# A change to a kernel

A Trainium2 kernel in raw Bass. Each change is traced through the code before it is run; then its result is given, and at the end why.

## The inputs

The reference program's inputs, by name, type and shape:

~~~text
L0_attn_x: float32 [4, 512, 128]
L0_attn_W_dq: float32 [64, 128]
L0_attn_W_uq: float32 [128, 64]
L0_attn_W_dkv: float32 [64, 128]
L0_attn_W_uk: float32 [128, 64]
L0_attn_W_uv: float32 [128, 64]
L0_attn_W_o: float32 [128, 128]
L0_ffn_router_w: float32 [128, 8]
L0_ffn_w0_kernel: float32 [8, 128, 688]
L0_ffn_w1_kernel: float32 [8, 128, 688]
L0_ffn_wo_kernel: float32 [8, 688, 128]
L1_attn_Wq: float32 [128, 128]
L1_attn_Wk: float32 [128, 128]
L1_attn_Wv: float32 [128, 128]
L1_attn_Wo: float32 [128, 128]
L1_attn_bo: float32 [128]
L1_ffn_Wr1: float32 [128, 32]
L1_ffn_br1: float32 [32]
L1_ffn_Wr2: float32 [32, 8]
L1_ffn_br2: float32 [8]
L1_ffn_Ws1: float32 [128, 512]
L1_ffn_bs1: float32 [512]
L1_ffn_Ws2: float32 [512, 128]
L1_ffn_bs2: float32 [128]
L1_ffn_We1: float32 [8, 128, 512]
L1_ffn_be1: float32 [8, 512]
L1_ffn_We2: float32 [8, 512, 128]
L1_ffn_be2: float32 [8, 128]
~~~

## The kernel

This version passes the check below. Parts that the changes do not touch are left out, as marked.

~~~python
from contextlib import ExitStack
import concourse.bass as bass
from concourse import mybir
F32 = mybir.dt.float32
F32R = mybir.dt.float32r
BF16 = mybir.dt.bfloat16
ALU = mybir.AluOpType
ACT = mybir.ActivationFunctionType
AX = mybir.AxisListType.X
P = 128
BATCH, SEQ, C = 4, 512, 128
TOK = BATCH * SEQ
TILES = TOK // P
# ... lines 14 to 16 left out
G, E = 8, 8
GTOK = TOK // G
CAP = (int(2.0 * GTOK / E) + 3) // 4 * 4
HID0 = 688
HCH = -(-HID0 // P)
HP = 8 * -(-HID0 // (8 * HCH))
HSZ = [min(HP, HID0 - HP * c) for c in range(HCH)]
SLOTS = E * CAP
SPLITS0 = HCH // 2
SPLIT_AT = {HCH - SPLITS0 + k: slice(2 * HP * k, min(2 * HP * (k + 1), HID0)) for k in range(SPLITS0)}
OUT0 = [2, 3, 4, 7]
DOWN0 = [4, 7]
TURN = [2, 4]
RING0 = 4
EP = SLOTS // P
HID1 = 512
ICH = HID1 // P
# ... lines 34 to 40 stand in the diff
HD = C // NH
KVL = 64
QUADS = NH // 4
UNITS = BATCH * QUADS
SCALE = float(HD) ** -0.5
NEG = -1e30
MROW = 3 * HD
MAXIMA = [(r, blocks) for r in range(4) for blocks in ((QT - 2, 0), (QT - 1,), (1,))]
NMAX = len(MAXIMA)
MAX_FIRST = [0, 2, 3, 5, 6, 8, 9, 10]
MAX_SECOND = {0: 1, 2: 4, 4: 7, 7: 11}
WEIGH = [(kt, q, q + (SEQ - P * kt) // 2) for kt in range(QT) for q in (P * kt, P * kt + (SEQ - P * kt) // 2)][:5]
WEIGH_LAST = [(QT - 2, SEQ - P, SEQ), (QT - 1, SEQ - P, SEQ)]
VW = 32
F1_LOADS = 6
EARLY = 4 * SLOTS // HID1
SPLIT_ORDER = [("up", e) for e in range(EARLY)] + [("router", 0)] + [("up", e) for e in range(EARLY, E1)] + \
# ... lines 58 to 66 left out
def constants():
# ... lines 68 to 83 left out
    part("q_lo")[:, 0] = np.where(lane // HD == 1, -1.0, 0.0)
    part("k_lo")[:, 0] = np.where(lane // HD == 2, -1.0, np.where((lane == MROW) | (lane == MROW + 1), 1.0, 0.0))
    part("k_one")[:, 0] = np.where((lane == MROW) | (lane == MROW + 1), 1.0, 0.0)
    return t
class Chain:
    def __init__(self, eng, sem):
        self.eng, self.sem, self.n, self.i, self.per = eng, sem, 0, None, 0
    def step(self, ins):
        self.need(self.mark(ins))
    def mark(self, ins):
        ins.then_inc(self.sem, 1)
        self.n += 1
        return self.n
    def need(self, n):
        self.eng.wait_ge(self.sem, n if self.i is None else self.i * self.per + n)
    def loop(self, i, per):
        self.i, self.per, self.start = i, per, self.n
# ... lines 101 to 104 left out
def program(nc, a, const, out):
    ctx = ExitStack()
    with ctx:
# ... lines 108 to 118 left out
        def const_part(name, rows=P):
            lo, hi = CONST_AT[name]
            return K[0:rows, lo:hi]
        IDENT, IOTA = const_part("ident"), const_part("iota")
# ... lines 123 to 131 left out
        X = sb("X", [P, TILES, C])
# ... lines 133 to 146 left out
        lg, ex, raw, eq, key, m1, rest, m2, place = [te("r_" + n) for n in
                                                   "lg ex raw eq key m1 rest m2 place".split()]
# ... lines 149 to 197 left out
        part, total = eo_f[:, TOK:TOK + 512], eo_f[:, TOK + 512:TOK + 1024]
        wT = eo_f[0:VW, TOK + 1024:TOK + 1024 + TOK // 2].bitcast(BF16)
        awk, at = {}, 0
        for n, rows, cols in (("dq", KVL, C), ("uq", C, KVL), ("dkv", KVL, C), ("uk", C, KVL), ("uv", C, KVL),
                              ("o", C, C), ("q1", C, C), ("k1", C, C), ("v1", C, C), ("o1", C, C),
                              ("uqT", KVL, C), ("woT0", C, C), ("mqT", C, C), ("keffT", KVL, C), ("veff", KVL, C), ("be1_rows", E1 * ICH, P), ("be2_rows", E1, C)):
            awk[n] = eo_f[0:rows, at:at + cols]
# ... lines 205 to 207 left out
        wq_rep = sb("wq_rep", [P, NH, 4, HD])
        wk_rep = sb("wk_rep", [P, NH, 4, HD])
# ... lines 210 to 222 left out
        prod = wide_part(0, 2 * NH * NH * HD).rearrange("p (s x) -> p s x", s=2)
        pvp = wide_part(4, 2 * NH * HD * NH).rearrange("p (s x) -> p s x", s=2)
# ... lines 225 to 228 left out
        vT_t = eo_f[:, 1024:1024 + 4 * C].rearrange("p (s d h) -> p s d h", s=4, d=HD)
        sc_t = eo_f[:, 1536:1536 + 4 * NH * NH].rearrange("p (s q k) -> p s q k", s=4, q=NH)
        pr_t = eo_f[:, 2560:2560 + 4 * NH * NH].rearrange("p (s q k) -> p s q k", s=4, q=NH)
        hmax, hsum, hrec = [sb(n, [P, 4, NH]) for n in ("hmax", "hsum", "hrec")]
        pvs = sb("pvs", [P, 2, NH, HD])
        heads_d = nc.dram_tensor("heads_d", (BATCH, NH, SEQ, HD), F32).ap()
        orec = sb("orec", [P, 16])
        otmp = sb("otmp", [P, 16, HD])
        prepared = [(uqT, KVL, C), (woT0, C, C), (wq_rep[:, :, 0:3, :], C, C), (mqT, C, C), (keffT, KVL, C), (veff, KVL, C),
                    (wk_rep[:, :, 0:3, :], C, C), (wv[:, :], C, C)] + \
                   [(wqkv[:, C * n:C * n + C], C, C) for n in range(3)] + \
                   [(woT1[:, :], C, C), (be1c[:, :, :].rearrange("p e c -> p (e c)"), P, E1 * ICH), (be2c[:, :], P, E1)]
        repeated = (2, 6)
        pairs = [ctx.enter_context(nc.psum_tensor(f"banks{n}", [P, 2, 512], F32)) for n in range(4)]
        B = [pairs[n // 2][:, n % 2, :] for n in range(8)]
        x_in, ident_in, const_in, aw_in, f0_in, f1_in, consts_up, zeros_up, x_out = [
            sem(n) for n in "x_in ident_in const_in aw_in f0_in f1_in consts_up zeros_up x_out".split()]
        vec_self, act_self, pool_self = sem("vec_self"), sem("act_self"), sem("pool_self")
        prep_ps, prep_sb = sem("prep_ps"), sem("prep_sb")
        ln = sems("ln", "var std xn xt_ps xt xl")
        split_h, split_l, d1_in = sem("split_h"), sem("split_l"), sem("d1_in")
        mx0 = sems("mx0", "w_in0 w_in1 wo_in0 wo_in1 wh wl oh ol m1 p1 m1c p2 gates gt cmb ei el hh rest")
        F0 = ("logits shifted ex disp disp_ps up gelu hid down eo eot_ps eot ct_ps ct out x")
# ... lines 252 to 258 stand in the diff
            s["half"] = half
            s["split"] = {3: 0, 5: 1}.get(half)
            s["pass"] = {0: 0, 2: 1}.get(half)
        def projected(n):
            return 2 + n if isinstance(n, int) and n < 6 else 6
        block = ctx.enter_context(nc.Block())
        def head_products(u, slot, q0, q1):
            n = q1 - q0
            q4 = qk_t[:, slot, 0:C].rearrange("p (q d) -> p q d", q=NH)[:, q0:q1, :].unsqueeze(2).to_broadcast([P, n, NH, HD])
            k4 = qk_t[:, slot, C:2 * C].rearrange("p (k d) -> p k d", k=NH).unsqueeze(1).to_broadcast([P, n, NH, HD])
            return prod[:, slot % 2, :].rearrange("p (q k d) -> p q k d", q=NH, k=NH)[:, q0:q1, :, :], q4, k4
        def expert_weights(n):
            which, e = SPLIT_ORDER[n]
            if which == "router":
                return wr1[:, :], wr1_h[:, :], wr1_l[:, :]
            if which == "up":
# ... lines 275 to 283 left out
        def _(sp):
            sp.dma_start(IDENT, const[:, 0:P]).then_inc(ident_in, 16)
# ... lines 286 to 330 left out
            def mixing(s):
                with sp.Fori(0, BATCH) as i:
                    for n in range(4):
                        sp.wait_ge(s["o"], 4 * i + n + 1)
                        sp.dma_start(heads_d[bass.ds(i, 1), :, P * n:P * n + P, :].rearrange("b h p d -> p (b h) d"),
                                     o_all[:, bass.ds(4 * i + n, 1), :].rearrange("p t (h d) -> p (t h) d", h=NH))\
                          .then_inc(s["o_out"], 16)
                    sp.wait_ge(s["o_out"], 64 * i + 64)
                    rows = heads_d[bass.ds(i, 1), :, :, :].rearrange("b h s d -> (b h s d)")
                    sp.dma_start(o_rows[:, bass.ds(4 * i, 4), :], rows.rearrange("(t p c) -> p t c", p=P, c=C))\
                      .then_inc(s["rows"], 16)
# ... lines 342 to 358 left out
        def _(pool):
# ... lines 360 to 365 left out
            def first_low(s):
                pool.wait_ge(mx0["wh"], SPLITS0 * (E * s["pass"] + 1))
                pool.tensor_tensor(w_l[0][:, :, :], w_f[0], w_h[:, :, :].bitcast(F32), ALU.subtract).then_inc(mx0["wl"], SPLITS0)
            def low_parts(s):
                def pair(i, last=False):
                    for n in range(2):
                        e = E * s["pass"] + 2 * i + n
                        for k, (rows, c) in enumerate(((HP, slice(0, HCH - 1)), (HSZ[-1], slice(HCH - 1, HCH)))):
                            pool.wait_ge(mx0["oh"], 2 * e + k + 1)
                            pool.tensor_tensor(wo_l[n][0:rows, c, :], wo_s[n][0:rows, c, :], wo_h[0:rows, n, c, :].bitcast(F32),
                                               ALU.subtract).then_inc(mx0["ol"], 1)
                        if not (last and n == 1):
                            gate(4 * i + 2 * n + 2, 1 - n)
                            for k, hc in enumerate(SPLIT_AT.values()):
                                pool.wait_ge(mx0["wh"], SPLITS0 * (e + 1) + k + 1)
                                pool.tensor_tensor(w_l[1 - n][:, :, hc], w_f[1 - n][:, :, hc], w_h[:, :, hc].bitcast(F32),
                                                   ALU.subtract).then_inc(mx0["wl"], 1)
                def gate(t, half):
                    rows = wide[:, bass.ds(t, 2), :].rearrange("p t (e c) -> p t e c", e=E)
                    dst = cmb[:, 2 * half:2 * half + 2, :].rearrange("p t (e c) -> p t e c", e=E)
                    pool.tensor_tensor(dst, rows, rest[:, bass.ds(t, 2), :].unsqueeze(3).to_broadcast([P, 2, E, CAP]), ALU.mult)\
# ... lines 387 to 392 left out
                pair(E // 2 - 1, last=True)
            def values(s):
                def fill(b, j):
                    pool.tensor_copy(va[j][:, :, :, 0:HD],
                                     vtok[:, bass.ds(4 * b, 4), 4 * HD * j:4 * HD * (j + 1)]
                                     .rearrange("p t (r d) -> p t r d", r=4)).then_inc(s["va"], 1)
                pool.wait_ge(s["v"], 4)
                for j in range(4):
                    ins = pool.memset(va[j][:, :, :, :], 0.0)
                ch.step(ins)
                for j in range(4):
                    pool.memset(va[j][:, :, :, HD:HD + 1], 1.0)
                for j in range(4):
                    fill(0, j)
                with pool.Fori(0, 3) as i:
                    for j in range(4):
                        pool.wait_ge(s["pv"], 4 * i + j + 1)
                        fill(i + 1, j)
            def mixing(s):
# ... lines 412 to 423 stand in the diff
                        pool.wait_ge(s["pv_free"], u - 1)
                    p4 = pr_t[:, j, :, :].unsqueeze(2).to_broadcast([P, NH, HD, NH])
                    v4 = vT_t[:, j, :, :].unsqueeze(1).to_broadcast([P, NH, HD, NH])
                    pool.tensor_tensor(pvp[:, j % 2, :].rearrange("p (q d k) -> p q d k", q=NH, d=HD), p4, v4, ALU.mult)\
                        .then_inc(s["pv"], 1)
                def step(u, j, first=False, last=False):
                    if not last:
# ... lines 431 to 437 stand in the diff
                    step(u, u)
                with pool.Fori(1, BATCH - 1) as i:
                    for n in range(4):
                        step(4 * i + n, n)
                for n in range(4):
                    step(12 + n, n, last=(n == 3))
                weigh(15, 3)
            def bias_row(s):
                pool.wait_ge(ln["xt"], BLOCKS * s["half"] + 1)
                pool.memset(h1[RH:RH + 1, :], 1.0).then_inc(s["ones_row"], 1)
            def split_weights():
                for n in range(SPLITS):
                    full, hi, lo = expert_weights(n)
                    pool.wait_ge(split_h, n + 1)
                    pool.tensor_tensor(lo, full, hi.bitcast(F32), ALU.subtract).then_inc(split_l, 1)
                pool.wait_ge(split_l, SPLITS)
            def mixture1(s):
                bias_row(s)
                for k in range(BLOCKS * ICH):
                    pool.wait_ge(s["silu"], k + 1)
                    pool.tensor_tensor(hid_l[:, k % RING, :], hid_f[:, k % RING, :],
                                       hid_h[:, k % RING, :].bitcast(F32), ALU.subtract).then_inc(s["rest_s"], 1)
                def add(i, e):
# ... lines 461 to 463 left out
                    if e == E - 1 and not (isinstance(i, int) and i == 0):
                        pool.wait_ge(s["out"], i)
                    pool.tensor_tensor(total if e == E - 1 else part, part, wout[:, e % 2, :], ALU.add).then_inc(s["sum"], 1)
                for e in range(1, E):
                    add(0, e)
                with pool.Fori(1, BLOCKS) as i:
                    for e in range(1, E):
                        add(i, e)
# ... lines 472 to 481 left out
        def _(act):
# ... lines 483 to 493 left out
            def high_weights(first, last):
                for n in range(first, last):
# ... lines 496 to 499 left out
            def take(k):
                dst, rows, cols = prepared[k]
                act.wait_ge(prep_ps, k + 1)
                src = B[k % 2][0:rows, 0:cols]
                if k in repeated:
                    src = src.rearrange("p (h d) -> p h d", h=NH).unsqueeze(2).to_broadcast([P, NH, 3, HD])
                act.activation(dst, src, ACT.Copy).then_inc(prep_sb, 1)
            def mixture0(s, first):
                norm(s)
                act.wait_ge(s["shifted"], 1)
                act.activation(ex[:, :, :], lg[:, :, :], ACT.Exp).then_inc(s["ex"], 1)
                act.activation(unused[:, :], IDENT[0:1, 0:1], ACT.Gelu_apprx_tanh)
# ... lines 512 to 530 left out
                def high(c, i, n, first, last):
                    if c < 2:
                        rows, cc = ((HP, slice(0, HCH - 1)), (HSZ[-1], slice(HCH - 1, HCH)))[c]
                        if c == 0:
                            act.wait_ge(mx0[f"wo_in{n}"], 32 * (i + 1) + 16 * E * s["pass"])
                        act.activation(wo_h[0:rows, n, cc, :], wo_s[n][0:rows, cc, :], ACT.Copy).then_inc(mx0["oh"], 1)
                    elif c == 2 and not (first and n == 0):
                        outputs(i if n else i - 1, 1 - n)
                    elif c in SPLIT_AT and not (last and n == 1):
# ... lines 540 to 543 left out
                def pair(i, first=False, last=False):
                    for n in range(2):
                        for c in range(HCH):
# ... lines 547 to 551 left out
                            high(c, i, n, first, last)
# ... lines 553 to 557 left out
                pair(E // 2 - 1, last=True)
# ... lines 559 to 568 left out
            def mixture1(s):
# ... lines 570 to 575 left out
                act.activation(ex[:, :, :], lg[:, :, :], ACT.Exp).then_inc(s["ex"], 1)
# ... lines 577 to 589 left out
                def expert(i, e):
                    for c in range(ICH):
                        hidden(BLOCKS * ICH + E * ICH * i + ICH * e + c, (ICH * e + c) % RING, e, c, c + 1 < ICH)
                        if c == 1:
                            act.wait_ge(s["wb_ps"], E * i + e + 1)
                            if not (isinstance(i, int) and i == 0 and e < 2):
# ... lines 596 to 608 left out
            def attention(s):
                norm(s)
                def hi(n, k):
                    act.wait_ge(s["a_full"], n + 1)
                    if isinstance(n, int) and 2 <= n < 6:
                        act.wait_ge(s["a_free"], n - 1)
                    act.activation(qk_hi[:, k, :], B[projected(n)], ACT.Identity, bias=(K_ONE if k else 0.0)).then_inc(s["a_hi"], 1)
                def max_hi(n, u, j):
                    act.wait_ge(s["a_full"], n + 1)
                    if not (isinstance(u, int) and u == 0):
                        act.wait_ge(s["nm_dma"], 32 * u)
                    act.activation(nm[:, 0, :], B[6][0:4, :], ACT.Identity, scale=-1.0).then_inc(s["nm_hi"], 1)
                def step(u, j, base, do):
                    n = base
                    for x in range(8):
                        kt, rp = x // 2, x % 2
                        q0 = P * kt
                        act.wait_ge(s["st"], 8 * u + x + 1)
                        act.activation(pt[:, kt, 2 * rp:2 * rp + 2, q0:SEQ], pairs[1 + rp][:, :, q0:SEQ],
                                       ACT.Exp, scale=SCALE).then_inc(s["exp"], 1)
                        if x in (0, 4) and "a" in do:
                            hi(n, x // 4)
                            n += 1
                        if x == 1 and "o" in do:
                            act.wait_ge(s["pv"], u)
                            act.activation(osb, B[7], ACT.Copy).then_inc(s["os"], 1)
                        if x == 2 and "m" in do:
                            max_hi(n, u + 1, (j + 1) % 4)
                            n += 1
# ... lines 638 to 642 left out
                    act.activation(vtok[:, 4 * q:4 * q + 4, :].rearrange("p t c -> p (t c)"), B[2 + q], ACT.Copy)\
                       .then_inc(s["v"], 1)
                step(0, 0, 7, "am")
                with act.Fori(0, 3) as i:
                    for n in range(4):
                        step(4 * i + 1 + n, (1 + n) % 4, 10 + 16 * i + 4 * n, "amo")
                step(13, 1, 58, "mo")
                norm_std(0, TILES - QT)
                step(14, 2, 60, "mo")
                step(15, 3, 62, "o")
                act.wait_ge(s["pv"], UNITS)
                act.activation(osb, B[7], ACT.Copy).then_inc(s["os"], 1)
                norm_std(TILES - QT, TILES)
            def mixing(s):
                norm(s)
                def evacuate(u, j):
# ... lines 659 to 665 stand in the diff
                       .then_inc(s["qkv"], 1)
                def exponentials(u, j):
                    act.wait_ge(s["sub"], u + 1)
                    act.activation(pr_t[:, j, :, :], sc_t[:, j, :, :], ACT.Exp, scale=SCALE).then_inc(s["ex"], 1)
                def turned(b):
                    act.wait_ge(s["ot_ps"], b + 1)
                    act.activation(o_T[:, :], B[6], ACT.Copy).then_inc(s["ot"], 1)
                for u in range(2):
                    evacuate(u, u)
                for u in range(5):
                    evacuate(u + 2, (u + 2) % 4)
                    exponentials(u, u % 4)
# ... lines 678 to 686 stand in the diff
                    exponentials(u, u % 4)
                    if u == 14:
                        norm_std(0, TILES - 8)
                turned(BATCH - 2)
                norm_std(TILES - 8, TILES - 4)
                turned(BATCH - 1)
                norm_std(TILES - 4, TILES)
            norm_std(0, TILES)
            mixture0(PH[0], True)
            attention(PH[1])
            mixture0(PH[2], False)
            mixture1(PH[3])
            mixing(PH[4])
            mixture1(PH[5])
        @block.vector
        def _(dve):
            ch = Chain(dve, vec_self)
            def bc(col, n=E):
                return col.unsqueeze(2).to_broadcast([P, TILES, n])
            def bce(row):
                return row.unsqueeze(1).to_broadcast([P, TILES, E])
            def tables():
                dve.wait_ge(ident_in, 16)
                dve.wait_ge(const_in, 32)
                dve.tensor_copy(ident_b[:, :], IDENT)
# ... lines 712 to 716 left out
            def norm_stats(t0, t1):
# ... lines 718 to 725 left out
                dve.tensor_scalar(std[:, t0:t1], mv[:, t0:t1, 1], EPS, None, ALU.add).then_inc(ln["var"], 1)
            def norm_apply(t0, t1, part):
                dve.wait_ge(ln["std"], part)
                ch.step(dve.reciprocal(rstd[:, t0:t1], std[:, t0:t1]))
                for t in range(t0, t1):
                    dve.tensor_scalar(XN[:, t, :], X[:, t, :], mv[:, t, 0:1], rstd[:, t:t + 1], ALU.subtract, ALU.mult)\
                       .then_inc(ln["xn"], 1)
            def norm(s):
                for q in range(BLOCKS):
                    dve.wait_ge(ln["xt"], BLOCKS * s["half"] + q + 1)
                    cols = slice(512 * q, 512 * q + 512)
                    dve.tensor_tensor(XTL[:, cols], B[q % 2], XTH[:, cols].bitcast(F32), ALU.subtract)\
                       .then_inc(ln["xl"], 1)
            def softmax(s, bank):
                dve.wait_ge(s["logits"], 1)
                lps = bank[:, 0:TILES * E].rearrange("p (t e) -> p t e", e=E)
                ch.step(dve.tensor_reduce(top[:, :], lps, AX, ALU.max))
                dve.tensor_tensor(lg[:, :, :], lps, bc(top[:, :]), ALU.subtract).then_inc(s["shifted"], 1)
                dve.wait_ge(s["ex"], 1)
                ch.step(dve.tensor_reduce(sm[:, :], ex[:, :, :], AX, ALU.add))
                ch.step(dve.reciprocal(rs[:, :], sm[:, :]))
                ch.step(dve.tensor_tensor(raw[:, :, :], ex[:, :, :], bc(rs[:, :]), ALU.mult))
            def first_max(src, gate, one_hot):
                ch.step(dve.tensor_reduce(gate[:, :], src[:, :, :], AX, ALU.max))
                ch.step(dve.tensor_tensor(eq[:, :, :], src[:, :, :], bc(gate[:, :]), ALU.is_equal))
                ch.step(dve.tensor_tensor(key[:, :, :], eq[:, :, :], bce(REV), ALU.mult))
                ch.step(dve.tensor_reduce(km[:, :], key[:, :, :], AX, ALU.max))
                ch.step(dve.tensor_tensor(one_hot[:, :, :], key[:, :, :], bc(km[:, :]), ALU.is_equal))
            def kept(ps, one_hot):
                ch.step(dve.scalar_tensor_tensor(one_hot[:, :, :], ps, float(CAP), one_hot[:, :, :], ALU.is_lt, ALU.mult))
            def place_of(ps, one_hot, at):
                return dve.scalar_tensor_tensor(at[:, :, :], ps, 1.0, one_hot[:, :, :], ALU.add, ALU.mult)
            def mixture0(s, first):
# ... lines 759 to 765 left out
                ch.step(dve.scalar_tensor_tensor(rest[:, :, :], m1[:, :, :], 0.5, raw[:, :, :], ALU.is_lt, ALU.mult))
# ... lines 767 to 775 left out
                ch.step(dve.tensor_tensor(m2[:, :, :], m2[:, :, :], bc(some2[:, :]), ALU.mult))
# ... lines 777 to 780 left out
                dve.tensor_tensor(place[:, :, :], place[:, :, :], key[:, :, :], ALU.add).then_inc(mx0["gates"], 1)
                dve.wait_ge(mx0["gates"], s["pass"] + 1)
                def gate_table():
                    ch.step(dve.tensor_tensor(m1[:, :, :], m1[:, :, :], bc(gate1[:, :]), ALU.mult))
                    ch.step(dve.tensor_tensor(m2[:, :, :], m2[:, :, :], bc(gate2[:, :]), ALU.mult))
                    dve.tensor_tensor(rest[:, :, :], m1[:, :, :], m2[:, :, :], ALU.add).then_inc(mx0["gt"], 1)
                def low_inputs(g):
                    dve.wait_ge(mx0["ei"], G * s["pass"] + g + 1)
                    dve.tensor_tensor(ei_l[:, :, g, :], B[5 + g % 2].rearrange("p (e c) -> p e c", e=E),
                                      ei_h[:, :, g, :].bitcast(F32), ALU.subtract).then_inc(mx0["el"], 1)
                for t in range(TILES):
                    dve.tensor_tensor(wide[:, t, :].rearrange("p (e c) -> p e c", e=E),
                                      IOTA.unsqueeze(1).to_broadcast([P, E, CAP]),
                                      place[:, t, :].unsqueeze(2).to_broadcast([P, E, CAP]), ALU.is_equal).then_inc(s["disp"], 1)
# ... lines 795 to 799 left out
                with dve.Fori(0, E // 2) as i:
                    for n in range(2):
                        for c in range(HCH):
# ... lines 803 to 806 left out
                            dve.tensor_tensor(hid0_f[0:m, ring, :], hid0_f[0:m, ring, :], B[2 + c % 2][0:m, :], ALU.mult)\
                               .then_inc(s["hid"], 1)
                            dve.wait_ge(mx0["hh"], E * HCH * s["pass"] + k + 1)
                            dve.tensor_tensor(hid0_l[0:m, ring, :], hid0_f[0:m, ring, :], hid0_h[0:m, ring, :].bitcast(F32),
                                              ALU.subtract).then_inc(mx0["rest"], 1)
# ... lines 812 to 822 left out
            def add_half(s, q, ps):
                dve.wait_ge(s["out"], q + 1)
                xq = X[:, 4 * q:4 * q + 4, :].rearrange("p t c -> p (t c)")
                ins = dve.scalar_tensor_tensor(xq, ps, 0.5, xq, ALU.mult, ALU.add)
                ins.then_inc(s["x"], 1)
                dve.wait_ge(s["x"], q + 1)
            def mixture1(s):
# ... lines 830 to 832 left out
                ch.step(dve.scalar_tensor_tensor(rest[:, :, :], m1[:, :, :], -2.0, raw[:, :, :], ALU.mult, ALU.add))
                first_max(rest, gate2, m2)
                dve.tensor_tensor(e2t[:, :], gate2[:, :], gate1[:, :], ALU.subtract).then_inc(s["dlt"], 1)
                dve.wait_ge(s["e2"], 1)
                ch.step(dve.tensor_scalar(dent[:, :], e2t[:, :], 1.0, None, ALU.add))
                ch.step(dve.reciprocal(w1t[:, :], dent[:, :]))
                ch.step(dve.tensor_tensor(w2t[:, :], w1t[:, :], e2t[:, :], ALU.mult))
                ch.step(dve.tensor_tensor(m1[:, :, :], m1[:, :, :], bc(w1t[:, :]), ALU.mult))
                ch.step(dve.tensor_tensor(m2[:, :, :], m2[:, :, :], bc(w2t[:, :]), ALU.mult))
                ch.step(dve.tensor_tensor(rest[:, :, :], m1[:, :, :], m2[:, :, :], ALU.add))
                for n in range(WPARTS - 1):
                    ch.step(dve.tensor_copy(m1_b[:, :, :], rest[:, :, :]))
                    ch.step(dve.tensor_copy(wpad[:, :, E * n:E * n + E], m1_b[:, :, :]))
                    ch.step(dve.tensor_tensor(rest[:, :, :], rest[:, :, :], wpad[:, :, E * n:E * n + E], ALU.subtract))
                dve.tensor_copy(wpad[:, :, E * (WPARTS - 1):E * WPARTS], rest[:, :, :]).then_inc(s["wpad"], 1)
                for i in range(BLOCKS):
                    dve.wait_ge(s["down"], i + 1)
                    dve.tensor_scalar(shared[:, 512 * i:512 * i + 512], B[SHARED_BANK[i]], be2c[:, E:E1], None, ALU.add)\
                       .then_inc(s["shared"], 1)
                def low(i, e, c):
# ... lines 853 to 856 left out
                    dve.tensor_tensor(hid_l[:, k, :], hid_f[:, k, :], hid_h[:, k, :].bitcast(F32),
                                      ALU.subtract).then_inc(s["rest"], 1)
# ... lines 859 to 862 left out
                def weigh(i, e):
                    dve.wait_ge(s["down"], BLOCKS + E * i + e + 1)
                    dve.wait_ge(s["wb"], E * i + e + 1)
                    if e > 2 or not (isinstance(i, int) and i == 0) and e < 2:
                        dve.wait_ge(s["sum"], (E - 1) * i + e - 2 + (e < 2))
                    dve.scalar_tensor_tensor(wout[:, e % 2, :], B[6 + e % 2], be2c[:, e:e + 1], wb[:, e % 2, :],
                                             ALU.add, ALU.mult).then_inc(s["wout"], 1)
                    if e == 0:
                        if not (isinstance(i, int) and i == 0):
                            dve.wait_ge(s["sum"], (E - 1) * i)
                        dve.wait_ge(s["wout"], E * i + 1)
                        dve.tensor_tensor(part, wout[:, 0, :], shared[:, bass.ds(512 * i, 512)], ALU.add)
                def add_out(i):
                    dve.wait_ge(s["out"], i + 1)
                    xq = X[:, bass.ds(4 * i, 4), :].rearrange("p t c -> p (t c)")
                    dve.scalar_tensor_tensor(xq, B[5], 0.5, xq, ALU.mult, ALU.add).then_inc(s["x"], 1)
                def block(i, first=False, last=False):
                    for e in range(E):
                        nxt = (i, e + 1) if e + 1 < E else (i + 1, 0)
                        more = e + 1 < E or not last
# ... lines 883 to 891 left out
                        if last and s["half"] + 1 < len(PH):
# ... lines 893 to 904 left out
                block(BLOCKS - 1, last=True)
# ... lines 906 to 910 left out
            def attention(s):
                def split(n, u, j, k):
# ... lines 913 to 915 left out
                    dve.scalar_tensor_tensor(dst[j], qk_hi[:, k, :].bitcast(F32), lo, B[projected(n)], ALU.mult, ALU.add)\
                       .then_inc(s["a_free"], 1)
                def max_lo(n, u, j):
                    dve.wait_ge(s["nm_hi"], u + 1)
                    dve.scalar_tensor_tensor(nm[:, 1, :], B[6][0:4, :], -1.0, nm[:, 0, :].bitcast(F32),
                                             ALU.mult, ALU.subtract).then_inc(s["nm"], 1)
                    dve.wait_ge(s["nm"], u + 1)
                    dve.sem_inc(s["a_free"], 1)
                def maxima(u, j, g):
# ... lines 925 to 927 left out
                    for qt in blocks:
                        ins = dve.tensor_reduce(mx[:, j % 2, qt, r:r + 1], B[g % 2][:, at:at + P * (qt + 1)], AX, ALU.max)
                        at += P * (qt + 1)
                    ins.then_inc(s["mx"], 1)
                def heads_out(n, u):
                    dve.wait_ge(s["a_full"], n + 1)
                    if not (isinstance(u, int) and u == 0):
                        dve.wait_ge(s["heads"], u)
                    o = B[6].rearrange("p (k v) -> p k v", v=VW)
                    ch.step(dve.reciprocal(orec[:, :], o[:, :, HD]))
                    rec = orec[:, :].unsqueeze(2).to_broadcast([P, 16, HD])
                    dve.tensor_tensor(otmp[:, :, :], o[:, :, 0:HD], rec, ALU.mult).then_inc(s["a_free"], 1)
                def heads_add(n, u, b, j):
                    dve.wait_ge(s["a_free"], n + 1)
                    o4 = otmp[:, :, :].rearrange("p (t r) d -> p t (r d)", r=4)
                    cols = slice(4 * HD * j, 4 * HD * (j + 1))
                    xs = X[:, bass.ds(4 * b, 4), cols]
                    dve.tensor_tensor(xs, xs, o4, ALU.add).then_inc(s["heads"], 1)
                def step(u, b, j, base, do):
                    n = base
                    for x in range(8):
                        if "b" in do:
                            maxima(u + 2, (j + 2) % 4, MAX_FIRST[x])
                        if x == 7 and "o" in do:
                            heads_add(n - 1, u - 1, b if j else b - 1, (j + 3) % 4)
                        if x in (1, 5) and "a" in do:
                            split(n, u + 3, (j + 3) % 4, x // 4)
                            n += 1
                        if x == 3 and "m" in do:
                            max_lo(n, u + 1, (j + 1) % 4)
                            n += 1
                        if x == 6 and "o" in do:
                            heads_out(n, u - 1)
                            n += 1
                        if "b" in do and x in MAX_SECOND:
                            maxima(u + 2, (j + 2) % 4, MAX_SECOND[x])
# ... lines 964 to 974 left out
                with dve.Fori(0, 3) as i:
                    ch.loop(i, 4)
# ... lines 977 to 982 left out
                norm_stats(0, done)
                step(14, 3, 2, 60, "mo")
                norm_apply(0, done, parts)
                step(15, 3, 3, 62, "o")
                heads_out(63, UNITS - 1)
                heads_add(63, UNITS - 1, 3, 3)
                dve.wait_ge(s["heads"], UNITS)
                norm_stats(done, TILES)
                norm_apply(done, TILES, parts)
            def mixing(s):
                def outputs(u, j):
                    dve.wait_ge(s["pv"], u + 1)
                    p4 = pvp[:, j % 2, :].rearrange("p (q d k) -> p q d k", q=NH, d=HD)
                    dve.tensor_reduce(pvs[:, j % 2, :, :], p4, AX, ALU.add).then_inc(s["pv_free"], 1)
                def divide(u, j):
                    dve.wait_ge(s["pv_free"], u + 1)
# ... lines 999 to 1038 stand in the diff
                    ch.end(BATCH - 2)
                step(13, 1)
                dve.wait_ge(s["x"], BATCH - 2)
                norm_stats(0, TILES - 8)
                step(14, 2)
                norm_apply(0, TILES - 8, parts)
# ... lines 1045 to 1051 stand in the diff
                add_out(BATCH - 1)
                dve.wait_ge(s["x"], BATCH)
                norm_stats(TILES - 4, TILES)
                norm_apply(TILES - 4, TILES, parts)
            dve.wait_ge(x_in, 64)
            mixture0(PH[0], True)
            attention(PH[1])
            mixture0(PH[2], False)
            mixture1(PH[3])
            mixing(PH[4])
            mixture1(PH[5])
        @block.tensor
        def _(pe):
            pe.wait_ge(ident_in, 16)
            w = awk
            gives = [(0, None, w["uq"]), (0, None, w["o"]),
                     (1, w["dq"], uqT),
# ... lines 1069 to 1075 left out
            def give(k):
                need, lhsT, rhs = gives[k]
                _, rows, cols = prepared[k]
                if need > 0:
                    pe.wait_ge(prep_sb, need)
                o = B[k % 2][0:rows, 0:cols]
                if lhsT is None:
                    ins = pe.transpose(o, rhs, IDENT[0:rhs.shape[0], 0:rhs.shape[0]])
# ... lines 1084 to 1086 left out
            def norm(s):
                for t in range(TILES):
# ... lines 1089 to 1093 left out
                    ins = pe.transpose(B[(t // 4) % 2][:, P * (t % 4):P * (t % 4) + P], XN[:, t, :], IDENT)
# ... lines 1095 to 1102 left out
            def mixture0(s, first):
# ... lines 1104 to 1153 left out
                def pair(i, first=False):
                    for n in range(2):
                        xin = [v[:, bass.ds(2 * i + n, 1), :, :].rearrange("p e g c -> p (e g c)") for v in (ei_h, ei_l)]
                        for c in range(HCH):
# ... lines 1158 to 1169 left out
                            if c in TURN:
                                k = TURN.index(c)
                                pe.wait_ge(mx0["cmb"], G * s["pass"] + 2 * i + n + 1)
                                for ep in range(EP):
                                    ins = pe.transpose(B[5 + k][:, P * ep:P * ep + P],
                                                       cmb[:, 2 * n + k, P * ep:P * ep + P], IDENT)
# ... lines 1176 to 1183 left out
                def slots_turn(g):
                    if g >= 2:
                        pe.wait_ge(s["eot"], g - 1)
                    for ep in range(EP):
                        ins = pe.transpose(B[g % 2][:, P * ep:P * ep + P], eo[:, g, 2 * ep:2 * ep + 2, :].rearrange("p e c -> p (e c)"), IDENT)
# ... lines 1189 to 1202 left out
            def mixture1(s):
# ... lines 1204 to 1217 left out
                def up(k, block, e, c):
                    if not (isinstance(k, int) and k < ICH):
# ... lines 1220 to 1241 left out
                for t in range(TILES):
                    if t % 4 == 0 and t >= 8:
                        pe.wait_ge(s["wt"], t // 4 - 1)
                    ins = pe.transpose(B[(t // 4) % 2][0:VW, P * (t % 4):P * (t % 4) + P], wpad[:, t, :], IDENT)
# ... lines 1246 to 1249 left out
                def up_next(i, e, c):
                    if c == 1 and not (isinstance(i, int) and i == 0 and e == 0):
# ... lines 1252 to 1256 left out
                def turn(i):
                    pe.wait_ge(s["sum"], (E - 1) * (i + 1))
                    if not (isinstance(i, int) and i == 0):
                        pe.wait_ge(s["x"], i)
                    for k in range(4):
                        ins = pe.transpose(B[5][:, P * k:P * k + P], total[:, P * k:P * k + P], IDENT)
                    ins.then_inc(s["out"], 1)
                def block(i, first=False, last=False):
                    for e in range(E):
                        for c in range(ICH):
                            if e + 1 < E:
                                up_next(i, e + 1, c)
                            elif not last:
# ... lines 1270 to 1282 left out
                block(BLOCKS - 1, last=True)
                turn(BLOCKS - 1)
            def attention(s):
# ... lines 1286 to 1288 left out
                def project(n, b, j, k):
                    if not (isinstance(n, int) and n < 6):
                        pe.wait_ge(s["a_free"], n)
                    w = (wq_rep, wk_rep)[k][:, 4 * j:4 * j + 4, :, :].rearrange("p r s d -> p (r s d)")
                    pe.matmul(B[projected(n)], w, XT[:, bass.ds(SEQ * b, SEQ)], start=True, stop=True).then_inc(s["a_full"], 1)
                def max_rows(n, u, j):
                    pe.wait_ge(s["a_free"], n)
                    pe.wait_ge(s["mx"], NMAX * (u + 1) + 1)
                    for qt in range(QT):
                        ins = pe.transpose(B[6][0:4, P * qt:P * qt + P], mx[:, j % 2, qt, :], IDENT)
                    ins.then_inc(s["a_full"], 1)
                def heads_turn(n, u):
                    pe.wait_ge(s["a_free"], n)
                    pe.wait_ge(s["os"], u + 1)
                    for qt in range(QT):
                        ins = pe.transpose(B[6][:, P * qt:P * qt + P], osb[:, P * qt:P * qt + P], IDENT)
# ... lines 1305 to 1324 left out
                def rows(u, j, g):
                    rows_mask(u, g)
                    rows_scores(j, g)
                def scores(u, j, x, beside=None):
                    kt, rp = x // 2, x % 2
                    q0 = P * kt
                    if not (isinstance(u, int) and u == 0 and x < 2):
                        pe.wait_ge(s["exp"], 8 * u + x - 1)
                    for k in range(2):
                        pe.matmul(pairs[1 + rp][:, k, q0:q0 + P], ident_b[:, :], mask_kq_b[:, :],
                                  start=True, stop=False, skip_group_check=True)
                    if beside is not None:
                        rows_scores(*beside)
                    for k in range(2):
                        r = 2 * rp + k
                        h = slice(32 * r, 32 * r + 32)
                        ins = pe.matmul(pairs[1 + rp][:, k, q0:SEQ], ks[j][h, P * kt:P * kt + P], qs[j][h, q0:SEQ],
                                        start=False, stop=True, skip_group_check=True)
                    ins.then_inc(s["st"], 1)
                def weigh(u, j, kt, q0, q1):
                    if kt == 0 and q0 == 0:
                        pe.wait_ge(s["va"], u + 1)
                        if not (isinstance(u, int) and u == 0):
# ... lines 1348 to 1352 left out
                    if kt == QT - 1:
                        ins.then_inc(s["pv"], 1)
                def step(u, b, j, base, do):
                    n = base
                    pe.wait_ge(s["a_free"], base)
                    pe.wait_ge(s["nm_dma"], 32 * (u + 1))
                    for x in range(8):
                        if "b" in do:
                            rows_mask(u + 2, MAX_FIRST[x])
                        scores(u, j, x, ((j + 2) % 4, MAX_FIRST[x]) if "b" in do else None)
                        if x == 0 and "a" in do:
                            project(n, b + 1 if j else b, (j + 3) % 4, 0)
                            n += 1
                        if x == 2 and "m" in do:
                            max_rows(n, u + 1, (j + 1) % 4)
                            n += 1
                        if x == 4 and "a" in do:
                            project(n, b + 1 if j else b, (j + 3) % 4, 1)
                            n += 1
                        if x == 6 and "o" in do:
                            heads_turn(n, u - 1)
                            n += 1
                        if "b" in do and x in MAX_SECOND:
                            rows(u + 2, (j + 2) % 4, MAX_SECOND[x])
                        if x < 2 and "o" in do:
                            weigh(u - 1, (j + 3) % 4, *WEIGH_LAST[x])
                        if x > 2:
                            weigh(u, j, *WEIGH[x - 3])
                for n in range(6):
                    project(n, 0, n // 2, n % 2)
                pe.wait_ge(s["a_free"], 2)
                for g in range(NMAX):
                    rows(0, 0, g)
# ... lines 1386 to 1391 left out
                for g in range(NMAX):
                    rows(1, 1, g)
# ... lines 1394 to 1400 left out
                step(15, 3, 3, 62, "o")
                for x in range(2):
                    weigh(UNITS - 1, 3, *WEIGH_LAST[x])
                heads_turn(63, UNITS - 1)
            def mixing(s):
                norm(s)
                def project(b):
                    pe.wait_ge(s["rows"], 16 * b + 16)
                    for k in range(4):
                        ins = pe.transpose(B[6][:, P * k:P * k + P], o_rows[:, 4 * b + k, :], IDENT)
                    ins.then_inc(s["ot_ps"], 1)
                    pe.wait_ge(s["ot"], b + 1)
                    if b > 0:
                        pe.wait_ge(s["x"], b)
                    for k in range(4):
                        o = B[7][:, P * k:P * k + P]
# ... lines 1417 to 1430 stand in the diff
            attention(PH[1])
            mixture0(PH[2], False)
            mixture1(PH[3])
            mixing(PH[4])
            mixture1(PH[5])
INPUTS = ["L0_attn_x", "L0_attn_W_dq", "L0_attn_W_uq", "L0_attn_W_dkv", "L0_attn_W_uk", "L0_attn_W_uv", "L0_attn_W_o",
          "L0_ffn_router_w", "L0_ffn_w0_kernel", "L0_ffn_w1_kernel", "L0_ffn_wo_kernel",
          "L1_attn_Wq", "L1_attn_Wk", "L1_attn_Wv", "L1_attn_Wo", "L1_attn_bo",
          "L1_ffn_Wr1", "L1_ffn_br1", "L1_ffn_Wr2", "L1_ffn_br2", "L1_ffn_Ws1", "L1_ffn_bs1", "L1_ffn_Ws2", "L1_ffn_bs2",
          "L1_ffn_We1", "L1_ffn_be1", "L1_ffn_We2", "L1_ffn_be2"]
def kernel(**inputs):
    import numpy as np
    import concourse.bacc as bacc
    from concourse.bass_utils import run_bass_kernel_spmd
    nc = bacc.Bacc("TRN2", target_bir_lowering=False, num_devices=1)
    arrays, args = {}, {}
# ... lines 1447 to 1456 left out
~~~

## The check

Each version is built for the chip and then run in the instruction-level simulator with its race detector on. The run must end, and the outputs must be finite and agree with the reference within bounds. A version can fail by a data race, a semaphore race, a deadlock, NaN or inf, wrong values, a read of memory that it has not written, or a refusal by the build. The simulator fills memory that was never written with NaN and refuses most reads of bytes that still belong to an earlier tile.

## Change 1, to the kernel above

~~~diff
--- before.py
+++ after.py
@@ -34,7 +34,7 @@
 E1 = E + 1
 RH = C // 4
 RING = 8
-POOL_HEADS = 5
+POOL_HEADS = 3
 WPARTS = 3
 SHARED_BANK = [6, 7, 5, 4]
 NH = 16
@@ -252,7 +252,7 @@
         F1 = ("ones_row h1_ps h1 logits shifted ex dlt e2 wpad wt_ps wt wb_ps wb up silu hi rest_s rest down shared "
               "wout sum out x")
         AT = ("v_ps v va a_full a_hi a_free mx_ps mx nm_hi nm nm_dma st exp pv os heads")
-        MX = "qkv_ps qkv prod max sub ex pv_free pv o o_out rows ot_ps ot out_ps x"
+        MX = "qkv_ps qkv prod made sc_ps sub ex pv_free pv o o_out rows ot_ps ot out_ps x"
         PH = [sems("f0a", F0), sems("at0", AT), sems("f0b", F0),
               sems("f1a", F1), sems("at1", MX), sems("f1b", F1)]
         for half, s in enumerate(PH):
@@ -412,12 +412,8 @@
                 def products(u, j):
                     pool.wait_ge(s["qkv"], u + 1)
                     if not (isinstance(u, int) and u < 2):
-                        pool.wait_ge(s["max"], u - 1)
+                        pool.wait_ge(s["sc_ps"], u - 1)
                     pool.tensor_tensor(*head_products(u, j, NH - POOL_HEADS, NH), ALU.mult).then_inc(s["prod"], 1)
-                def less_max(u, j):
-                    pool.wait_ge(s["max"], u + 1)
-                    m3 = hmax[:, j, :].unsqueeze(2).to_broadcast([P, NH, NH])
-                    pool.tensor_tensor(sc_t[:, j, :, :], sc_t[:, j, :, :], m3, ALU.subtract).then_inc(s["sub"], 1)
                 def weigh(u, j):
                     pool.wait_ge(s["ex"], u + 1)
                     if not (isinstance(u, int) and u < 2):
@@ -431,7 +427,6 @@
                         products(u + 1, (j + 1) % 4)
                     if not first:
                         weigh(u - 1, (j + 3) % 4)
-                    less_max(u, j)
                 products(0, 0)
                 step(0, 0, first=True)
                 for u in range(1, 4):
@@ -659,7 +654,7 @@
                     act.wait_ge(s["qkv_ps"], u + 1)
                     if not (isinstance(u, int) and u < 4):
                         act.wait_ge(s["pv"], u - 3)
-                        act.wait_ge(s["max"], u - 3)
+                        act.wait_ge(s["sub"], u - 3)
                     act.activation(qk_t[:, j, :], B[2 + j % 2][:, 0:2 * C], ACT.Copy)
                     act.activation(vT_t[:, j, :, :].rearrange("p d h -> p h d"),
                                    B[2 + j % 2][:, 2 * C:3 * C].rearrange("p (h d) -> p h d", h=NH), ACT.Copy)\
@@ -678,9 +673,9 @@
                 with act.Fori(0, BATCH - 2) as i:
                     for n in range(4):
                         evacuate(4 * i + n + 7, (n + 3) % 4)
-                        exponentials(4 * i + n + 5, (n + 1) % 4)
                         if n == 2:
                             turned(i)
+                        exponentials(4 * i + n + 5, (n + 1) % 4)
                 for u in range(13, TILES):
                     if u + 2 < TILES:
                         evacuate(u + 2, (u + 2) % 4)
@@ -999,40 +994,42 @@
                     r3 = hrec[:, j, :].unsqueeze(2).to_broadcast([P, NH, HD])
                     dve.tensor_tensor(o_all[:, bass.ds(u, 1), :].rearrange("p t (q d) -> p (t q) d", q=NH),
                                       pvs[:, j % 2, :, :], r3, ALU.mult).then_inc(s["o"], 1)
-                def step(u, j, score=True, total=True, out=True):
-                    summed = ch.n
+                def step(u, j, score=True, exps=True, out=True):
+                    last, summed = (j + 3) % 4, ch.n
                     if score:
                         dve.wait_ge(s["qkv"], u + 1)
-                        made = ch.mark(dve.tensor_tensor(*head_products(u, j, 0, NH - POOL_HEADS), ALU.mult))
+                        if not (isinstance(u, int) and u < 2):
+                            dve.wait_ge(s["sc_ps"], u - 1)
+                        dve.tensor_tensor(*head_products(u, j, 0, NH - POOL_HEADS), ALU.mult).then_inc(s["made"], 1)
+                    if exps:
+                        dve.wait_ge(s["sc_ps"], u)
+                        scores = B[4 + (j + 1) % 2][:, 0:NH * NH].rearrange("p (q k) -> p q k", q=NH)
+                        top_of = ch.mark(dve.tensor_reduce(hmax[:, last, :], scores, AX, ALU.max))
                     if out:
                         ch.need(summed)
                         inverse = ch.mark(dve.reciprocal(hrec[:, (j + 2) % 4, :], hsum[:, (j + 2) % 4, :]))
+                    if exps:
+                        ch.need(top_of)
+                        m3 = hmax[:, last, :].unsqueeze(2).to_broadcast([P, NH, NH])
+                        dve.tensor_tensor(sc_t[:, last, :, :], scores, m3, ALU.subtract).then_inc(s["sub"], 1)
+                    if out:
                         outputs(u - 2, (j + 2) % 4)
-                    if score:
-                        ch.need(made)
-                        dve.wait_ge(s["prod"], u + 1)
-                        p4 = prod[:, j % 2, :].rearrange("p (q k d) -> p q k d", q=NH, k=NH)
-                        reduced = ch.mark(dve.tensor_reduce(sc_t[:, j, :, :], p4, AX, ALU.add))
-                    if out:
                         ch.need(inverse)
                         divide(u - 2, (j + 2) % 4)
-                    if score:
-                        ch.need(reduced)
-                        dve.tensor_reduce(hmax[:, j, :], sc_t[:, j, :, :], AX, ALU.max).then_inc(s["max"], 1)
-                    if total:
+                    if exps:
                         dve.wait_ge(s["ex"], u)
-                        ch.mark(dve.tensor_reduce(hsum[:, (j + 3) % 4, :], pr_t[:, (j + 3) % 4, :, :], AX, ALU.add))
+                        ch.mark(dve.tensor_reduce(hsum[:, last, :], pr_t[:, last, :, :], AX, ALU.add))
                 def add_out(b):
                     dve.wait_ge(s["out_ps"], b + 1)
                     xq = X[:, bass.ds(4 * b, 4), :].rearrange("p t c -> p (t c)")
                     dve.tensor_tensor(xq, B[7], xq, ALU.add).then_inc(s["x"], 1)
-                step(0, 0, total=False, out=False)
+                step(0, 0, exps=False, out=False)
                 step(1, 1, out=False)
                 step(2, 2)
                 step(3, 3)
                 step(4, 0)
                 with dve.Fori(0, BATCH - 2) as i:
-                    ch.loop(i, 16)
+                    ch.loop(i, 12)
                     for n in range(4):
                         step(4 * i + n + 5, (n + 1) % 4)
                     add_out(i)
@@ -1045,7 +1042,7 @@
                 step(15, 3)
                 step(16, 0, score=False)
                 add_out(BATCH - 2)
-                step(17, 1, score=False, total=False)
+                step(17, 1, score=False, exps=False)
                 dve.wait_ge(s["x"], BATCH - 1)
                 norm_stats(TILES - 8, TILES - 4)
                 norm_apply(TILES - 8, TILES - 4, parts)
@@ -1417,14 +1414,29 @@
                         pe.matmul(o, o_T[:, P * k:P * k + P], woT1[:, :], start=True, stop=False)
                         ins = pe.matmul(o, ones[:, :], bo_r[:, :], start=False, stop=True)
                     ins.then_inc(s["out_ps"], 1)
-                for t in range(TILES):
+                def queries(t):
                     pe.wait_ge(ln["xt"], BLOCKS * s["half"] + t // 4 + 1)
                     if t >= 2:
                         pe.wait_ge(s["qkv"], t - 1)
                     pe.matmul(B[2 + t % 2][:, 0:3 * C], xt_tile(t), wqkv[:, :], start=True, stop=True)\
                       .then_inc(s["qkv_ps"], 1)
-                    if t in (9, 13):
-                        project((t - 9) // 4)
+                def scores(u):
+                    pe.wait_ge(s["prod"], u + 1)
+                    pe.wait_ge(s["made"], u + 1)
+                    if u >= 2:
+                        pe.wait_ge(s["sub"], u - 1)
+                    p4 = prod[:, u % 2, :].rearrange("p (x d) -> p x d", d=HD)
+                    for d in range(HD):
+                        ins = pe.matmul(B[4 + u % 2][:, 0:NH * NH], IDENT, p4[:, :, d], start=(d == 0), stop=(d == HD - 1))
+                    ins.then_inc(s["sc_ps"], 1)
+                queries(0)
+                queries(1)
+                for u in range(TILES):
+                    if u + 2 < TILES:
+                        queries(u + 2)
+                    scores(u)
+                    if u in (7, 11):
+                        project((u - 7) // 4)
                 project(BATCH - 2)
                 project(BATCH - 1)
             mixture0(PH[0], True)
~~~

### Trace

1. The hunks, in order:
 - `POOL_HEADS` goes 5 → 3. DVE takes heads 0–12 and Pool heads 13–15.
 - In `MX`, semaphore `max` is dropped; `made` and `sc_ps` are added.
 - Pool `products` waits on `sc_ps`. Pool `less_max` and its call are removed.
 - ACT `evacuate` waits on `sub` instead of `max`.
 - In the ACT loop, `turned(i)` moves ahead of `exponentials`.
 - DVE `step` is rewritten. Scores come from banks 4/5; `hmax`, the subtraction and `hsum` all serve tile u-1. `ch.loop` goes 16 → 12, and `total` becomes `exps`.
 - The DVE tail call is renamed to `step(17, 1, score=False, exps=False)`.
 - PE gets `queries` and `scores`. HD matmuls against IDENT go into `B[4 + u % 2]`, and `project` moves to u = 7 and 11.

2. Head split. `head_products(u, j, 0, 13)` writes `prod[:, u%2]` rows q 0–12 and Pool writes 13–15. All 16 are covered without overlap. `scores(u)` waits `prod >= u+1` and `made >= u+1`, so both parts exist before the PE reads.

3. Can `prod[u%2]` be overwritten while PE reads it? Both writers wait `sc_ps >= u-1` from u = 2. That count means `scores(u-2)`, the last user of the slot, completed. The increment sits on the last matmul, and the Trainium skill (TensorE) says matmuls complete in program order. Ordered.

4. Shape and legality of the new matmul. NH = 16 and HD = 8, so `p4[:, :, d]` is 256 columns at stride 8, giving 1 KiB of output inside one 2 KiB bank. The group starts at d = 0 and stops at d = 7. IDENT is F32 and already feeds the PE; the declaration behind `prod` is in left-out lines. Each bank holds one open group, so no other `start` clears its bits.

5. Banks 4 and 5. PE rewrites the bank at tile u after `sub >= u-1`, meaning sub(u-2) is done. That DVE subtraction waited on `top_of`, so the max reduction has finished as well. DVE reads `B[4 + (j+1) % 2]`, and (u+1)%2 equals (u-1)%2, the bank of `scores(u-1)`. The wait `sc_ps >= u` matches it. The VectorE instruction has one PSUM tensor input; `m3` is in SBUF.

6. Chain count. A full step marks `top_of`, `inverse` and `hsum`, three in all, so four steps give 12. `summed` is read before the step's marks and names the previous step's `hsum`. At trip i = 1 it is offset by 12, which agrees with the queue.

7. Removed waits on `max`. `evacuate(u)` reuses slot u%4 after `sub >= u-3`. sub(u-4) follows `sc_ps(u-4)`, which follows both products of tile u-4, so `qk_t` is free; `pv >= u-3` frees `vT_t`. For `sc_t`, sub(v) comes after the DVE wait `ex >= v` in the preceding step, which covers the read of exp(v-4).

8. Middle trip, around `project(0)`. PE at u = 7 issues `queries(9)`, `scores(7)`, `project(0)`. ACT at i = 0, n = 2 runs `evacuate(9)`, which needs `sub >= 6` and `pv >= 6`, then `turned(0)`. `scores(7)` needs made(7) from DVE step 7, which needs `ex >= 6` from step 6, given at n = 0. `project(0)` needs `o >= 4` through the row transfer, and divide(3) is in step 5. ACT then reaches `exponentials(7)`, needing sub(7) from step 8, which needs `scores(7)`. No cycle here, and the moved `turned` is what avoids one. At i = 1, u = 11 is the same with `x >= 1`, supplied by `add_out(0)` after step 8.

9. Last trips on DVE. The order is `step(13, 1)`, wait `x >= 2`, `norm_stats(0, TILES - 8)`, `step(14, 2)`, `norm_apply(0, TILES - 8, parts)`, `step(15, 3)`. The hunk positions put `norm_apply` directly before `step(15, 3)`. In the new `step`, sub belongs to tile u-1: step 13 raises `sub` to 13, step 14 to 14, step 15 to 15.

10. ACT side. For u = 13: `evacuate(15)`, then `exponentials(13)` waits `sub >= 14`, met by step 14. For u = 14: `exponentials(14)` waits `sub >= 15`. Only after it comes `if u == 14: norm_std(0, TILES - 8)`.

11. Does `norm_apply` need that `norm_std`? It begins with `dve.wait_ge(ln["std"], part)` and then takes the reciprocal of `std[:, 0:8]`, which this `norm_std` is to produce. The update of `parts` is in left-out lines. A count not covering this call would have left `std` unordered in the passing version too, so the wait must include it.

12. The cycle: DVE stands in `norm_apply` until `ln["std"]` rises. ACT raises it only after `exponentials(14)`, which stands on `sub >= 15`. The only increments of `sub` are now in DVE `step`, and the fifteenth is in `step(15, 3)`, behind the blocked `norm_apply` on the same queue. Pool cannot help, because `less_max` is gone.

13. Comparison with the earlier code, as a test of this finding. There, step 14 itself raised `max` to 15 and Pool's `less_max(14)` gave `sub` 15 without DVE's step 15. So ACT could pass `exponentials(14)` while DVE waited. Moving the subtraction one step later on DVE removed that path.

14. Remaining tail: step 16 would give sub(15), then `turned(2)` follows on ACT and `add_out(2)` on DVE. Those orders fit, but they lie beyond the cycle.

15. Weighing. The buffers, banks and counts traced above are ordered, and no earlier fault shows. The DVE–ACT cycle at tile 14 does not depend on timing: every schedule arrives at it. The forecast is a deadlock in the mixing phase, with DVE on `ln["std"]` and ACT on `sub >= 15`.

Verdict before the run: it deadlocks (chance of passing: 4 in 100).

### Result

The version deadlocked.

~~~text
DeadlockException: Deadlock detected!
simulate(): machine quiescent with 26 timeline(s) still parked — deadlock:
  core 0 I-10377: parked on SemWait { wait: SyncWait { sync_type: semaphore, id: 217, ant_name: Some("at1_made"), wait_mode: sem_ge_imm, wait_value: Some(16), wait_reg: None }, receive_overhead_ns: 12 }
  core 0 I-11686: parked on SemWait { wait: SyncWait { sync_type: semaphore, id: 223, ant_name: Some("at1_o"), wait_mode: sem_ge_reg, wait_value: None, wait_reg: Some("SP_tmp_284") }, receive_overhead_ns: 0 }
  core 0 I-2662: parked on SemWait { wait: SyncWait { sync_type: semaphore, id: 219, ant_name: Some("at1_sub"), wait_mode: sem_ge_imm, wait_value: Some(15), wait_reg: None }, receive_overhead_ns: 8 }
[cut]
~~~

## Trying a fix

Step 12 found this cycle: the printed `at1_sub` wait for 15 is ACT's `exponentials(14)`, and `at1_made` 16 is PE's `scores(15)`, both short of DVE's `step(15, 3)`. The message is cut before DVE's wait. The repair must run `norm_std(0, TILES - 8)` before `exponentials(14)`.

~~~diff
--- before.py
+++ after.py
@@ -681,5 +681,5 @@
                         evacuate(u + 2, (u + 2) % 4)
                     exponentials(u, u % 4)
-                    if u == 14:
+                    if u == 13:
                         norm_std(0, TILES - 8)
                 turned(BATCH - 2)
~~~

`exponentials(13)` needs `sub` 14 from step 14, and the statistics precede that step, so ACT can release `norm_apply` before it waits for 15. The order of the `norm_std` calls and every count stay. In the tail, `turned(2)` follows `sub` 16 from step 16, and `add_out(2)` follows that step. The remaining risk is a race or a wrong value in the new score path that the deadlock hid, or a wait in left-out lines. Chance of passing: 86 in 100.

The patched version passed the check.

The run confirms that this placement ends the deadlock and that the rest of the change passes, though the patched version was not run on a chip. The patch cures the fault and keeps the whole change. It gives up only having `exponentials(14)` issued before this `norm_std`. The cause's "must run" is too strong: placing `norm_apply(0, TILES - 8, parts)` after `step(15, 3)` on DVE would also break the cycle.

## Why change 1 failed

The deciding rule comes from the code: each engine works through its own waits in order, so an increment cannot come from behind a wait that depends on it. Before the change, the `sub` that ACT awaited came from Pool's `less_max(14)` after DVE's step 14, so it did not stand behind `norm_apply`.

A chip would hang as well: the cycle is in the kernel's own semaphore waits, independent of timing. Not run.

The trace in hindsight. Step 12 decided it, joining steps 9 and 10.

Step 8 is false in "the moved `turned` is what avoids one". With `exponentials(7)` first, ACT would need `sub` at 8 from DVE step 8, which needs `sc_ps` at 8. `scores(7)` precedes `project(0)` on PE and gives that, so the old order makes no cycle either.

Step 11 rested on left-out lines for `parts` and inferred the wait. The patched version moves only `norm_std` on ACT and passes, which supports it. Recounting step 6's 12 marks per trip and step 13's `max` of 15 confirms both.

To carry over. When an increment moves to a later software-pipeline step or to another engine, recheck every wait that now stands before it on its engine, one-off calls in the loop's tail included: none of them may need, directly or through other engines, what the consumer does only after it has waited for that increment.
